# A change to a kernel

A Trainium2 kernel in raw Bass. Each change is traced through the code before it is run; then its result is given, and at the end why.

## The inputs

From the reference program:

~~~python
kernel_name = 'mk_adj_resnorm_d4_adj_r2_aa1e63'
~~~

The reference program's inputs, by name, type and shape:

~~~text
x: float32 [2048, 256]
adj: float32 [2048, 2048]
L0_gnn_W: float32 [8, 256, 32]
L0_gnn_b: float32 [8, 32]
L1_gnn_W: float32 [256, 1024]
L1_gnn_a: float32 [4, 512, 1]
L2_gnn_W1: float32 [512, 256]
L2_gnn_b1: float32 [256]
L2_gnn_W2: float32 [512, 256]
L2_gnn_b2: float32 [256]
L3_gnn_W: float32 [256, 256]
~~~

## The kernel

This version passes the check below. Parts that the changes do not touch are left out, as marked.

~~~python
import math
from contextlib import ExitStack
import concourse.bass as bass
from concourse import mybir
def graph_stack(nc, x_in, xt_in, adj_in, w0_in, b0_in, w1_in, a_in, w2a_in, b1_in, w2b_in, b2_in, w3_in, out):
    F32, F16, BF16 = mybir.dt.float32, mybir.dt.float16, mybir.dt.bfloat16
    ALU, ACT, AX = mybir.AluOpType, mybir.ActivationFunctionType, mybir.AxisListType
    P = 128
    N, D = x_in.shape
    T = N // P
    H, A2 = a_in.shape[0], a_in.shape[1]
    K2 = D // P
    R = 4
    CH = 2 * R * P
    BANKS = CH // P
    SLOTS = 4
    GROUPS = (N // CH) * H
    STEPS = GROUPS * T
    PW = D + 2
    WS = 64.0
    LCAP = 6 * math.log(2.0)
    SLOPE = 0.01
    EPS = 1e-5
    AHEAD = 3
    WARM = 28
    FRONT = 192
    POOL_LOWS = 6
    NL = 16
    LW = N // (NL // 2)
    JH = T // 2
    FIRST_LOADS = (0, 2, 1, 3)
    ctx = ExitStack()
    with ctx:
        def sb(name, shape, dt):
            return ctx.enter_context(nc.sbuf_tensor(name, shape, dt))
        def sem(name):
            return ctx.enter_context(nc.semaphore(name))
# ... lines 38 to 44 left out
        w3 = sb("w3", [P, 2, K2, D], F16)
        rho = sb("rho", [P, 2, CH], F32)
        ring_a = sb("ring_a", [P, SLOTS, CH], F32)
        ring_hl = sb("ring_hl", [P, SLOTS, 2, CH], F16)
        ident = sb("ident", [P, P], F16)
        ident_f = sb("ident_f", [P, P], F32)
        head_of = sb("head_of", [P, H], F32)
        stat = sb("stat", [P, R, 6], F32)
        stat_end = sb("stat_end", [P, 2, 6], F32)
        mv = sb("mv", [P, R, 2], F32)
        veps = sb("veps", [P, R], F32)
        rstd = sb("rstd", [P, R], F32)
        epsv = sb("epsv", [P, 1], F32)
        capv = sb("capv", [P, 1], F32)
        y = sb("y", [P, BANKS, D], F32)
        dsel = sb("dsel", [P, H], F32)
        dcol = sb("dcol", [P, 1], F32)
        held = sb("held", [P, 1], F32)
        total = sb("total", [P, R, D], F32)
        b12 = w0[:, :, :, :].rearrange("p a k f -> p (a k f)").bitcast(F32).rearrange("p (a f) -> p a f", a=2)
        bias0 = y[:, BANKS - 1, :]
        warm = y[:, 0, 0:P // 2].bitcast(F16)
        neghalf = sb("neghalf", [P, T], F32)
        deg = sb("deg", [P, T], F32)
        degp = sb("degp", [P, T], F32)
        dis = sb("dis", [P, T], F32)
        disw = sb("disw", [P, T], F32)
        dis2w = sb("dis2w", [P, T], F32)
        wa = sb("wa", [P, K2, 2, H], F32)
        was = sb("was", [P, 2, K2, 2, H], F16)
        sd = sb("sd", [P, 2, H, T], F32)
        dall = sd[:, 1, :, :].rearrange("p h t -> p t h")
        dmx = sb("dmx", [P, H], F32)
# ... lines 78 to 83 left out
        ps = ctx.enter_context(nc.psum_tensor("ps", [P, 8, 512], F32))
        s_dram = nc.dram_tensor("s_scratch", [H, N], F32, kind="Internal").ap()
        def part(base, words, dt, text, **kw):
            v = base[:, words[0]:words[1]]
            if dt is not F32:
                v = v.bitcast(dt)
            return v.rearrange(text, **kw) if text else v
        LOW = D + 8
        PSET = T * (LOW + D) // 2
        pset = [part(arena, (s * PSET, (s + 1) * PSET), F16, "p (t f) -> p t f", t=T) for s in range(2)]
        own = part(arena, (2 * PSET, 2 * PSET + T * D), F32, "p (t f) -> p t f", t=T)
        hid = part(arena, (2 * PSET + T * D, 2 * PSET + 2 * T * D), F32, "p (t f) -> p t f", t=T)
        STAGES = 4
        SW = JH * LW
        stage = part(arena, (PSET, PSET + STAGES * SW), F32, "p (s w) -> p s w", s=STAGES)
        w1f = part(arena, (PSET + STAGES * SW, PSET + STAGES * SW + K2 * H * D), F32, "p (k h f) -> p k h f", k=K2, h=H)
        o = PSET + STAGES * SW + K2 * H * D
        w1ff = w1f.rearrange("p k h f -> p k (h f)")
        xts = part(arena, (PSET + STAGES * SW, PSET + STAGES * SW + T * D), F32, "p (t c) -> p t c", t=T)
        abc = part(arena, (o, o + H * A2), F32, "p (h s f) -> p h s f", h=H, s=2)
        VW = T * H * PW // 2
        val = [part(arena, (s * VW, (s + 1) * VW), F16, "p (t h f) -> p t h f", t=T, h=H) for s in range(2)]
        a_flat = ring_a[:, :, :].rearrange("p a c -> p (a c)")
        xs = part(a_flat, (0, R * D), F16, "p (s q f) -> p s q f", s=R, q=2)
        w0f = part(a_flat, (R * D, R * D + K2 * D), F32, "p (k f) -> p k f", k=K2)
        w3f = part(a_flat, (R * D + K2 * D, R * D + 2 * K2 * D), F32, "p (k f) -> p k f", k=K2)
        r_flat = rho[:, :, :].rearrange("p a c -> p (a c)")
        w2af = part(r_flat, (0, 4 * D), F32, "p (s k f) -> p k s f", s=2, k=K2)
        w2bf = part(r_flat, (4 * D, 8 * D), F32, "p (s k f) -> p k s f", s=2, k=K2)
        SROWS = H * T
        srow = r_flat[0:SROWS, 0:P]
        prod = part(a_flat, (2 * CH, 2 * CH + H * D), F32, "p (h f) -> p h f", h=H)
        xg = part(y[:, :, :].rearrange("p a f -> p (a f)"), (0, BANKS * D), F16, "p (s q f) -> p s q f", s=BANKS, q=2)
        sd_bank = ps[:, 7, 0:2 * H * T].rearrange("p (t c) -> p t c", t=T)
        xt = ring_hl[:, :, :, :].rearrange("p a b c -> p (a b c)").rearrange("p (t c) -> p t c", t=T)
        ld_x = [sem(f"ld_x{i}") for i in range(R)]
        ld_xt = [sem(f"ld_xt{i}") for i in range(R + 1)]
        ld_adj = [sem(f"ld_adj{i}") for i in range(STAGES)]
        ld_w0 = [sem(f"ld_w0{i}") for i in range(K2)]
        ld_w3, ld_w1, ld_w2a, ld_w2b, ld_a, ld_b, ld_b12 = (sem(n) for n in (
            "ld_w3", "ld_w1", "ld_w2a", "ld_w2b", "ld_a", "ld_b", "ld_b12"))
        s_cast, s_cast_act = sem("s_cast"), sem("s_cast_act")
        s_id0, s_id, s_one, s_nh = sem("s_id0"), sem("s_id"), sem("s_one"), sem("s_nh")
        s_wh, s_wl = sem("s_wh"), sem("s_wl")
        s_w0h, s_w0l = sem("s_w0h"), sem("s_w0l")
        s_prod, s_wa, s_wah, s_was = sem("s_prod"), sem("s_wa"), sem("s_wah"), sem("s_was")
        s_xb = sem("s_xb")
        s_hi, s_lo = sem("s_hi"), sem("s_lo")
        s_warm = sem("s_warm")
        s_tc = [sem(f"s_tc{i}") for i in range(2)]
# ... lines 134 to 138 left out
        s_stat, s_aggr, s_ve, s_rstd, s_norm = (sem(n) for n in ("s_stat", "s_aggr", "s_ve", "s_rstd", "s_norm"))
# ... lines 140 to 151 left out
        s_out = sem("s_out")
        def tiles(eng, lo, hi, body):
            t = lo
            while t % R and t < hi:
                body(t, t % R)
                t += 1
            if hi - t > R:
                with eng.Fori(t // R, hi // R) as r:
                    for u in range(R):
                        body(r * R + u, u)
            else:
                for u in range(t, hi):
                    body(u, u % R)
        def groups(eng, body, after):
            body(0, 0, 0)
            with eng.Fori(0, H - 1) as c:
                body(c * 2 + 1, c, 1)
                body(c * 2 + 2, c + 1, 0)
            body(GROUPS - 1, H - 1, 1)
            after(GROUPS - 1)
        CHUNKS = [(0, 1), (1, 2)] + [(t, t + 2) for t in range(2, T, 2)]
        def xt_loaded(t):
            return ld_xt[t // R + 1 if t else 0], 16
        def cast_done(n):
            if n < STAGES:
                return (s_cast_act if n % 2 else s_cast), n // 2 + 1
            return s_cast_act, n + 1 - STAGES // 2
        def cast_of(n):
            src = stage[:, n % STAGES, :].rearrange("p (j w) -> p j w", j=JH)
            return adj[:, (n % 2) * JH:(n % 2 + 1) * JH, (n // 2) * LW:(n // 2 + 1) * LW], src
        PLACES = {3: {5: [0], 6: [1, 2], 7: [3, 4], 8: [5, 6], **{t: [t - 2] for t in range(9, T)}},
                  4: {6: [0], 7: [1], 8: [2, 3], 9: [4], 10: [5], 11: [6, 7], 12: [8], 13: [9], 14: [10, 11], 15: [12]}}
        TAKES = {3: {5: [0], 6: [1, 2], 7: [3, 4], 8: [5, 6], **{t: [t - 2] for t in range(9, T)}},
                 4: {4: [0], 5: [1], 6: [2, 3], 7: [4], 9: [5], 10: [6, 7], 11: [8], 12: [9], 14: [10, 11], 15: [12]}}
        LEFT = {3: T - 2, 4: T - 3}
        TURN_OVER = T - 1
        def turned(k, t):
            return s_tc[t % 2], 16 * ((k - 1) * T // 2 + t // 2 + 1)
        def prep_bank(k, u):
            return ps[:, 4 + u, :]
        at = bass.ds
        block = ctx.enter_context(nc.Block())
        @block.sync
        def _(sp):
            xr = x_in.rearrange("(t p) d -> p t d", p=P)
            sp.dma_start(xts[:, 0, :], xt_in[:, 0, :]).then_inc(ld_xt[0], 16)
            for r in range(R):
                first = max(r * R, 1)
                sp.dma_start(xts[:, first:(r + 1) * R, :], xt_in[:, first:(r + 1) * R, :]).then_inc(ld_xt[r + 1], 16)
            adj_n = adj_in.rearrange("c h p w -> (c h) p w")
            def load_adj(n):
                if n >= STAGES:
                    sp.wait_ge(*cast_done(n - STAGES))
                sp.dma_start(stage[:, n % STAGES, :], adj_n[n]).then_inc(ld_adj[n % STAGES], 16)
            for n in FIRST_LOADS:
                load_adj(n)
            sp.dma_start(bias0, b0_in.rearrange("(a n) -> a n", a=1).partition_broadcast(P)).then_inc(ld_b, 16)
            def load_x(r):
                sp.dma_start(x[:, r * R:(r + 1) * R, :], xr[:, r * R:(r + 1) * R, :]).then_inc(ld_x[r], 16)
            load_x(0)
            load_adj(4)
            load_x(1)
            load_adj(5)
            sp.wait_ge(s_lo, T)
            sp.dma_start(w1f, w1_in.rearrange("(k p) (h f) -> p k h f", p=P, h=H)).then_inc(ld_w1, 16)
            sp.dma_start(abc.rearrange("p h s f -> p (h s f)"),
                         a_in.rearrange("h f a -> a (h f)").partition_broadcast(P)).then_inc(ld_a, 16)
            load_adj(6)
            load_adj(7)
            load_x(2)
            load_adj(8)
            load_x(3)
            for n in range(9, NL - 2):
                load_adj(n)
            sp.dma_start(part(r_flat, (0, 4 * D), F32, "p (c f) -> p c f", c=4),
                         w2a_in.rearrange("(c p) f -> p c f", p=P)).then_inc(ld_w2a, 16)
            sp.dma_start(part(r_flat, (4 * D, 8 * D), F32, "p (c f) -> p c f", c=4),
                         w2b_in.rearrange("(c p) f -> p c f", p=P)).then_inc(ld_w2b, 16)
            sp.dma_start(w3f, w3_in.rearrange("(k p) f -> p k f", p=P)).then_inc(ld_w3, 16)
            for n in range(NL - 2, NL):
                load_adj(n)
            for t in range(T):
                if t >= 2:
                    sp.wait_ge(*turned(1, t - 2))
                sp.wait_ge(s_lo, T + t + 1)
                sp.dma_start_transpose(xt[:, t, :].rearrange("p (c i) -> p c i", c=2 * K2),
                                       xg[:, t % BANKS, :, :].rearrange("p q f -> p (q f)")).then_inc(s_tc[t % 2], 16)
# ... lines 239 to 241 left out
            def load_rho(h, q):
                sp.dma_start(rho[:, q, :], s_dram[at(h, 1), q * CH:(q + 1) * CH].partition_broadcast(P))\
                  .then_inc(ld_rho[q], 16)
            load_rho(0, 0)
# ... lines 246 to 250 left out
            for k in (2, 3, 4):
                if k > 2:
                    sp.wait_ge(s_w, k * T)
                for t in range(T):
                    if t >= 2:
                        sp.wait_ge(*turned(k, t - 2))
                    if k == 2 and t % R == 0:
                        if t // R < SLOTS - 1:
                            sp.wait_ge(s_mm, (GROUPS - 1) * (T - 1) + T - SLOTS + t // R + 1)
                        else:
                            sp.wait_ge(s_z, GROUPS * BANKS)
                    sp.wait_ge(s_lo, k * T + t + 1)
                    sp.dma_start_transpose(xt[:, t, :].rearrange("p (c i) -> p c i", c=2 * K2),
                                           xs[:, t % R, :, :].rearrange("p q f -> p (q f)")).then_inc(s_tc[t % 2], 16)
            def store(t, u):
                sp.wait_ge(s_norm, t + (3 * T + 1))
                sp.dma_start(out.rearrange("(t p) d -> t p d", p=P)[at(t, 1)].rearrange("a p d -> p (a d)"),
                             x[:, at(t, 1), :].rearrange("p a d -> p (a d)")).then_inc(s_out, 16)
            tiles(sp, 0, T, store)
            sp.wait_ge(s_out, 16 * T)
        LAST_BANKS = [*range(R, BANKS), *range(R)]
        prep_w = {0: w0, 2: w2a, 3: w2b, 4: w3}
        def tile_of(buf, t):
            return buf[:, at(t, 1), :].rearrange("p a f -> p (a f)")
        @block.scalar
        def _(act):
# ... lines 277 to 279 left out
            def w0_hi(kk):
                act.wait_ge(ld_w0[kk], 16)
                nc.scalar.activation(w0[:, 0, kk, :], w0f[:, kk, :], ACT.Copy, scale=WS)\
                  .then_inc(s_wh if kk == K2 - 1 else s_w0h, 1)
            def split_hi(k, t, u, src, ready):
                ready(act)
                if k == 2 and t >= R:
                    act.wait_ge(*turned(2, t - R))
                nc.scalar.activation(xs[:, u, 0, :], tile_of(src, t), ACT.Copy).then_inc(s_hi, 1)
            def take_p(k, t, u):
                act.wait_ge(s_w, t + (k * T + 1))
                b = prep_bank(k, u)
                dst = pset[k % 2][:, at(t, 1), 0:D].rearrange("p a f -> p (a f)")
                src = b[:, D:2 * D] if k in (2, 3) else b[:, 0:D]
                if k == 4:
                    nc.scalar.activation(tile_of(own, t), src, ACT.Copy, scale=dis2w[:, at(t, 1)])
                nc.scalar.activation(dst, src, ACT.Copy, scale=disw[:, at(t, 1)] if k == 4 else 1 / WS)\
                  .then_inc(s_ph, 1)
            def joint(k, src, ready):
                for t in range(AHEAD, T + AHEAD + 1):
                    if t < T:
                        split_hi(k, t, t % R, src, lambda e: ready(e, t))
                    if t - AHEAD > 0:
                        take_p(k, t - AHEAD - 1, (t - AHEAD - 1) % R)
            def w1_hi(kk):
                act.wait_ge(ld_w1, 16)
                ins = nc.scalar.activation(w1[:, 0, kk, :], w1ff[:, kk, :], ACT.Copy, scale=WS)
                if kk == K2 - 1:
                    ins.then_inc(s_wh, 1)
            def turned_hi(lo, hi):
                act.wait_ge(*xt_loaded(lo))
                nc.scalar.activation(xt[:, lo:hi, 0:D], xts[:, lo:hi, :], ACT.Copy).then_inc(s_hi, hi - lo)
            turned_hi(*CHUNKS[0])
            w0_hi(0)
            w0_hi(1)
            for chunk in CHUNKS[1:5]:
                turned_hi(*chunk)
            turned_after = {0: 5, 1: 6, 3: 7, 5: 8}
            for t in range(T):
                take_p(0, t, t % R)
                if t in turned_after:
                    turned_hi(*CHUNKS[turned_after[t]])
            for n, bi in enumerate((b1_in, b2_in)):
                act.dma_start(b12[:, n, :], bi.rearrange("(a n) -> a n", a=1).partition_broadcast(P)).then_inc(ld_b12, 16)
            def cast_n(n):
                act.wait_ge(ld_adj[n % STAGES], (n // STAGES + 1) * 16)
                nc.scalar.activation(*cast_of(n), ACT.Copy).then_inc(s_cast_act, 1)
            def w2_hi():
                for buf, src, s in ((w2a, w2af, ld_w2a), (w2b, w2bf, ld_w2b)):
                    act.wait_ge(s, 16)
                    nc.scalar.activation(buf[:, 0, :, :].rearrange("p k (s f) -> p k s f", s=2), src, ACT.Copy,
                                         scale=WS).then_inc(s_wh, 1)
            def w3_hi():
                act.wait_ge(ld_w3, 16)
                nc.scalar.activation(w3[:, 0, :, :], w3f, ACT.Copy, scale=WS).then_inc(s_wh, 1)
            def was_hi():
                act.wait_ge(s_wa, 4 * K2)
                nc.scalar.activation(was[:, 0], wa[:, :, :, :], ACT.Copy, scale=WS).then_inc(s_wah, 1)
            def gat_hi(t):
                act.wait_ge(s_norm, t + 1)
                if t >= BANKS:
                    act.wait_ge(*turned(1, t - BANKS))
                nc.scalar.activation(xg[:, t % BANKS, 0, :], x[:, t, :], ACT.Copy).then_inc(s_hi, 1)
            for n in (1, 3, 4, 5):
                cast_n(n)
            w1_hi(0)
            w1_hi(1)
            cast_n(6)
            CAST = cast_n
            behind = {0: [(CAST, 7)], 3: [(CAST, 8)], 4: [(CAST, 9)], 5: [(CAST, 10)], 6: [(CAST, 11)], 7: [(CAST, 12)],
                      8: [(CAST, 13)], 9: [(CAST, 14)], 10: [(w2_hi,)], 11: [(CAST, 15)], 12: [(was_hi,)], 13: [(w3_hi,)]}
            for t in range(T):
                gat_hi(t)
                for step, *n in behind.get(t, []):
                    step(*n)
            def rho_exp(h, q):
                act.wait_ge(ld_rho[q], (h + 1) * 16)
                nc.scalar.activation(rho[:, q, :], rho[:, q, :], ACT.Exp, scale=-(1 - SLOPE),
                                     bias=capv[:, :]).then_inc(s_rx, 1)
            def value_hi(t, u):
                for half in range(2):
                    act.wait_ge(s_ht, t * 2 + (half + 1))
                    nc.scalar.activation(
                        val[0][:, at(t, 1), 2 * half:2 * half + 2, 0:D].rearrange("p a h f -> p (a h) f"),
                        ps[:, 2 * u + half, :].rearrange("p (h f) -> p h f", h=2), ACT.Copy, scale=1 / WS)\
                      .then_inc(s_yh, 1)
# ... lines 366 to 377 left out
            def exp_adj(p, h, q, jt):
                if not (isinstance(p, int) and p == 0 and jt < SLOTS):
                    act.wait_ge(s_al, p * T + (jt + 1 - SLOTS))
                act.wait_ge(s_shift, H)
                nc.scalar.activation(ring_a[:, jt % SLOTS, :], adj[:, jt, q * CH:(q + 1) * CH], ACT.Exp,
                                     bias=shift[:, at(h, 1), jt]).then_inc(s_e, 1)
            def att_hi(p, jt):
                act.wait_ge(s_a, p * T + (jt + 1))
                if jt > 3:
                    act.wait_ge(s_mm, p * (T - 1) + (jt - 3))
                elif isinstance(p, int) and p == 0:
                    act.wait_ge(s_ht, 2 * R * (jt + 1))
                elif jt == 3:
                    act.wait_ge(s_z, p * BANKS)
                else:
                    act.wait_ge(s_mm, p * (T - 1) + (jt - 2))
                nc.scalar.activation(ring_hl[:, jt % SLOTS, 0], ring_a[:, jt % SLOTS], ACT.Copy).then_inc(s_ah, 1)
# ... lines 395 to 401 left out
            def scale_attention(p):
                for b in range(BANKS):
                    act.wait_ge(s_rd, p * BANKS + (b + 1))
                    nc.scalar.activation(y[:, b, :], ps[:, b, 0:D], ACT.Copy, scale=rden[:, b:b + 1]).then_inc(s_ev, 1)
            def group(p, h, q):
                first = isinstance(p, int) and p == 0
                for jt in range(T):
                    if first and jt < SLOTS:
                        continue
                    if jt == 4 and not first:
# ... lines 412 to 421 left out
                    if jt == T - 1 and isinstance(p, int) and p == GROUPS - 1:
                        act.wait_ge(s_al, STEPS - SLOTS + 1)
                        for t in range(AHEAD):
                            split_hi(2, t, t, x, lambda e: e.wait_ge(s_norm, t + (T + 1)))
            groups(act, group, lambda p: att_hi(p, T - 1))
            joint(2, x, lambda e, t: e.wait_ge(s_norm, t + (T + 1)))
            for k in (3, 4):
                tiles(act, 0, T, lambda t, u: take_p(k, t, u))
        @block.tensor
        def _(pe):
            TERMS = [(0, 0), (0, 1), (1, 0)]
            def project(k, t, u):
# ... lines 434 to 437 left out
                else:
                    pe.wait_ge(s_lo, t + 1)
                if k == 2 and t < R:
                    pe.wait_ge(s_ev, BANKS * (GROUPS - 1) + 1 + t)
# ... lines 442 to 445 left out
                def xpart(a, kk):
                    return xtt[:, (a * K2 + kk) * P:(a * K2 + kk + 1) * P]
# ... lines 448 to 463 left out
            def agg_step(a, k, it, bank, j, done):
                width = D + 1 if a == 0 else D
                pp = pset[k % 2]
                lhs = adj[:, j, at(it * P, P)]
                nc.tensor.matmul(ps[:, bank, 0:width], lhs, pp[:, j, 0:width], start=(j == 0), stop=False)
                ins = nc.tensor.matmul(ps[:, bank, 0:D], lhs, pp[:, j, LOW:LOW + D], start=False, stop=(j == T - 1))
                if done:
                    ins.then_inc(s_acc, 1)
            def group0(a, k, js):
                if 0 in js and len(js) > 1:
                    order = [(j, it) for it in range(R) for j in js]
                else:
                    order = [(j, it) for j in js for it in range(R)]
                for n, (j, it) in enumerate(order):
                    if n < len(js) or it == 0:
                        pe.wait_ge(s_c, k * T + j + 1)
                    if j == 0 and a > 0:
                        pe.wait_ge(s_sum, (a - 1) * T + T - R + it + 1)
                    agg_step(a, k, it, it, j, j == T - 1)
            def joint(k, a, due, ready=lambda j: None):
                j = 0
                for t in range(T):
                    project(k, t, t % R)
                    while j < due(t):
                        ready(j)
                        group0(a, k, [j])
                        j += 1
                while j < T:
                    ready(j)
                    group0(a, k, [j])
                    j += 1
            def last_tile():
                pe.wait_ge(s_sum, 4 * T - R)
                for b, lo, hi, done in ((R - 1, 0, FRONT, s_accp), (R, FRONT, D, s_acc)):
                    for j in range(T):
                        lhs = adj[:, j, (T - 1) * P:T * P]
                        for half, first in ((0, j == 0), (1, False)):
                            ins = nc.tensor.matmul(ps[:, b, lo:hi], lhs,
                                                   pset[0][:, j, LOW * half + lo:LOW * half + hi],
                                                   start=first, stop=(half == 1 and j == T - 1))
                    ins.then_inc(done, 1)
            def rest(a, knext, ready):
                k = (0, 2, 3, 4)[a]
                def one(t, u):
                    pe.wait_ge(s_sum, t + (a * T - R + 1))
                    for j in range(T):
                        if j % JH == 0:
                            ready(t, u, j // JH)
                        for n in PLACES[knext].get(t, []) if knext in PLACES and j == T - 2 else []:
                            project(knext, n, n % R)
                        agg_step(a, k, t, u, j, j == T - 1)
                one(R, 0)
                if knext in PLACES:
                    for t in range(R + 1, T):
                        one(t, t % R)
                else:
                    tiles(pe, R + 1, T if a < 3 else T - R, one)
                if a == 3:
                    for t in range(T - R, T - 1):
                        one(t, t % R)
                    last_tile()
            def tail(k, a):
                group0(a, k, range(0, 5))
                for n, t in enumerate(range(LEFT[k], T)):
                    project(k, t, t % R)
                    group0(a, k, range(5 + 4 * n, 9 + 4 * n if t < T - 1 else T))
            pe.wait_ge(s_warm, 1)
            for _ in range(WARM):
                nc.tensor.matmul(ps[:, 0, 0:P], warm, warm, start=True, stop=True)
            def columns_cast(j):
                if j == 0:
                    pe.wait_ge(s_one, 1)
                if j % JH == 0:
                    pe.wait_ge(*cast_done(STAGES // 2 + j // JH))
            joint(0, 0, lambda t: max(2 * (t + 3 - T), 0), columns_cast)
            def cast_ready(t, u, half):
                pe.wait_ge(s_cast_act, t + (half + 1 - u % 2 - STAGES // 2))
            rest(0, None, cast_ready)
            def values_half(t, u, half):
                xtt = tile_of(xt, t)
                if not (isinstance(t, int) and t < R):
                    pe.wait_ge(s_yl, t * 2 + (half + 1 - 2 * R))
                steps = [(a, b, kk) for kk in range(K2) for a, b in TERMS]
                for n, (a, b, kk) in enumerate(steps):
                    ins = nc.tensor.matmul(ps[:, 2 * u + half, :], xtt[:, (a * K2 + kk) * P:(a * K2 + kk + 1) * P],
                                           w1[:, b, kk, half * 512:(half + 1) * 512],
                                           start=(n == 0), stop=(n == len(steps) - 1))
                ins.then_inc(s_ht, 1)
            def values(t, u):
                for half in range(2):
                    values_half(t, u, half)
            pe.wait_ge(s_wl, 2)
            pe.wait_ge(s_was, 1)
            shares = [range(0, 3), range(3, 6), range(6, 9), range(9, 11), range(11, 13), range(13, 15)]
            for n, share in enumerate(shares):
                for t in share:
                    project(1, t, t % R)
# ... lines 561 to 573 left out
            def group(p, h, q):
                first = isinstance(p, int) and p == 0
                for jt in range(T):
                    pe.wait_ge(s_al, p * T + (jt + 1))
                    for b in range(BANKS):
                        if isinstance(p, int) and p == GROUPS - 1 and jt == T - 1:
                            b = LAST_BANKS[b]
                        if jt == 0 and first:
                            pe.wait_ge(s_yl, 2 * T - 2 * R + b + 1)
                        if jt == 0 and not first:
                            pe.wait_ge(s_ev, p * BANKS + (b + 1 - BANKS))
                        hi = ring_hl[:, jt % SLOTS, 0, b * P:(b + 1) * P]
                        lo = ring_hl[:, jt % SLOTS, 1, b * P:(b + 1) * P]
                        v_hi, v_lo = (val[s][:, jt, at(h, 1), 0:D + 1 - s].rearrange("p a f -> p (a f)")
                                      for s in range(2))
                        acc = ps[:, b, 0:D + 1]
                        nc.tensor.matmul(acc, hi, v_hi, start=(jt == 0), stop=False)
                        nc.tensor.matmul(ps[:, b, 0:D], hi, v_lo, start=False, stop=False)
                        ins = nc.tensor.matmul(acc, lo, v_hi, start=False, stop=(jt == T - 1))
                        if jt == T - 1:
                            ins.then_inc(s_z, 1)
# ... lines 595 to 602 left out
            def attention_read(j):
                if j == 0:
                    pe.wait_ge(s_ev, BANKS * GROUPS)
# ... lines 606 to 612 left out
        def _(dve):
            def cast_n(n):
                dve.wait_ge(ld_adj[n % STAGES], (n // STAGES + 1) * 16)
                nc.vector.tensor_copy(*cast_of(n)).then_inc(s_cast, 1)
            def split_lo(k, t, u, src):
                dve.wait_ge(s_hi, t + (k * T + 1))
                nc.vector.tensor_sub(xs[:, u, 1, :], tile_of(src, t), xs[:, u, 0, :]).then_inc(s_lo, 1)
            def take(k, t, u):
                b = prep_bank(k, u)
                dve.wait_ge(s_ph, t + ((k - (k > 1)) * T + 1))
                hi = pset[k % 2][:, at(t, 1), 0:D].rearrange("p a f -> p (a f)")
                lo = pset[k % 2][:, at(t, 1), LOW:LOW + D].rearrange("p a f -> p (a f)")
                ot = tile_of(own, t)
                if k in (2, 3):
                    nc.vector.scalar_tensor_tensor(ot, b[:, 0:D], 1 / WS, b12[:, k - 2, :],
                                                   op0=ALU.mult, op1=ALU.add)
                src = b[:, D:2 * D] if k in (2, 3) else b[:, 0:D]
                nc.vector.scalar_tensor_tensor(lo, src, disw[:, at(t, 1)] if k == 4 else 1 / WS, hi,
                                               op0=ALU.mult, op1=ALU.subtract).then_inc(s_c, 1)
            def hold(s, value):
                dve.wait_ge(s, value)
                nc.vector.memset(held[:, :], 0.0)
            def statistics(l, slot):
                nc.vector.bn_stats(stat[:, slot, :], x[:, l - T, :]).then_inc(s_stat, 1)
                hold(s_stat, l + 1)
                nc.vector.bn_aggr(mv[:, slot, :], stat[:, slot, :]).then_inc(s_aggr, 1)
            def normalise(l, slot, xt_, src):
                dve.wait_ge(s_rstd, l + 1)
                nc.vector.tensor_scalar(xt_, src, mv[:, slot, 0:1], rstd[:, slot:slot + 1],
                                        ALU.subtract, ALU.mult).then_inc(s_norm, 1)
            def stages(a, k, t, u):
                q, l = t + a * T, t + (a - 2) * T
                acc, xt_, ot, ht_, tot = ps[:, u, 0:D], tile_of(x, t), tile_of(own, t), tile_of(hid, t), total[:, u, :]
                def first():
                    if a == 0:
                        dve.wait_ge(s_xb, t + 1)
                    dve.wait_ge(s_acc, q + 1)
                    if a == 0:
                        nc.vector.tensor_copy(deg[:, at(t, 1)], ps[:, u, D:D + 1]).then_inc(s_deg, 1)
                        nc.vector.tensor_tensor(tot, acc, xt_, ALU.add).then_inc(s_sum, 1)
                    elif a == 3:
                        nc.vector.scalar_tensor_tensor(ot, acc, dis[:, at(t, 1)], ot, op0=ALU.mult, op1=ALU.add)\
                          .then_inc(s_sum, 1)
                    else:
                        nc.vector.tensor_tensor(ht_ if a == 1 else ot, acc, ot, ALU.add).then_inc(s_sum, 1)
                def relu():
                    dve.wait_ge(s_sum, q + 1)
                    if a == 1:
                        nc.vector.tensor_scalar(ht_, ht_, 0.0, None, ALU.max).then_inc(s_h, 1)
                    elif a == 2:
                        nc.vector.scalar_tensor_tensor(ot, ot, 0.0, ht_, op0=ALU.max, op1=ALU.add).then_inc(s_u, 1)
                def residual():
                    if a == 2:
                        dve.wait_ge(s_u, t + 1)
                    else:
                        dve.wait_ge(s_sum, q + 1)
                    nc.vector.scalar_tensor_tensor(tot, ot, 0.0, xt_, op0=ALU.max, op1=ALU.add).then_inc(s_v, 1)
                def stats():
                    if a == 0:
                        dve.wait_ge(s_sum, q + 1)
                    else:
                        dve.wait_ge(s_v, l + 1)
                    nc.vector.bn_stats(stat[:, u, :], tot).then_inc(s_stat, 1)
                def aggregate_stats():
                    hold(s_stat, q + 1)
                    nc.vector.bn_aggr(mv[:, u, :], stat[:, u, :]).then_inc(s_aggr, 1)
# ... lines 679 to 686 left out
                def split():
                    if t < R:
                        dve.wait_ge(*turned(k - 1, t + T - R))
                    else:
                        dve.wait_ge(*turned(k, t - R))
                    if a == 1:
                        dve.wait_ge(s_h, t + 1)
                        nc.vector.tensor_scalar(xs[:, u, 0, :], ht_, 0.0, None, ALU.max).then_inc(s_hi, 1)
                    else:
                        nc.vector.tensor_scalar(xs[:, u, 0, :], tot, mv[:, u, 0:1], rstd[:, u:u + 1],
                                                ALU.subtract, ALU.mult).then_inc(s_hi, 1)
# ... lines 698 to 715 left out
            def last_sums():
# ... lines 717 to 719 left out
                for n, (lo, hi) in enumerate(((0, FRONT), (FRONT, D))):
                    s_done, s_s, s_r = ((s_accp, s_sump, s_vp), (s_acc, s_sum, s_v))[n]
                    dve.wait_ge(s_done, (1, 4 * T)[n])
                    ot, tot = own[:, t, lo:hi], total[:, u, lo:hi]
                    nc.vector.scalar_tensor_tensor(ot, ps[:, u + n, lo:hi], dis[:, t:t + 1], ot,
                                                   op0=ALU.mult, op1=ALU.add).then_inc(s_s, 1)
                    dve.wait_ge(s_s, (1, 4 * T)[n])
                    nc.vector.scalar_tensor_tensor(tot, ot, 0.0, x[:, t, lo:hi], op0=ALU.max, op1=ALU.add)\
                      .then_inc(s_r, 1)
                    dve.wait_ge(s_r, (1, 2 * T)[n])
# ... lines 730 to 733 left out
            def other_sums(a, k, fill={}):
                def one(t, u):
                    early, late_ = stages(a, k, t, u)[0], stages(a, k, t - 1, (u - 1) % R)[1]
                    if isinstance(t, int) and t == R:
                        late_ = []
                    if isinstance(t, int) and t in fill:
                        late_ += fill[t]
                    for n in range(max(len(early), len(late_))):
                        for st in early[n:n + 1] + late_[n:n + 1]:
                            st()
                def whole(t):
                    early, late_ = stages(a, k, t, t % R)
                    before = stages(a, k, t - 1, (t - 1) % R)[1] if a == 2 and R < t <= TURN_OVER else []
                    for n in range(max(len(early), len(before))):
                        for st in early[n:n + 1] + before[n:n + 1]:
                            st()
# ... lines 750 to 753 left out
                    if a == 2 and t >= TURN_OVER:
                        for st in late_:
                            st()
                peeled = T - R if k is not None else 1
                for t in range(R, R + peeled):
                    if k in TAKES:
                        whole(t)
                    else:
                        one(t, t % R)
                tiles(dve, R + peeled, T if k is not None else T - R, one)
                if k is None:
                    for t in range(T - R, T - 1):
                        one(t, t % R)
# ... lines 767 to 771 left out
            def sum_products(n):
                dve.wait_ge(s_prod, n + 1)
                heads = slice(2 * (n % 2), 2 * (n % 2) + 2)
                nc.vector.reduce_sum(wa[:, n // 4, n // 2 % 2, heads], prod[:, heads], axis=AX.X).then_inc(s_wa, 1)
            def turned_lo(lo, hi):
                dve.wait_ge(s_hi, hi)
                nc.vector.tensor_sub(xt[:, lo:hi, D:2 * D], xts[:, lo:hi, :], xt[:, lo:hi, 0:D]).then_inc(s_lo, hi - lo)
            turned_lo(*CHUNKS[0])
            for kk, hi_made, lo_made in ((0, s_w0h, s_w0l), (1, s_wh, s_wl)):
                dve.wait_ge(hi_made, 1)
                nc.vector.scalar_tensor_tensor(w0[:, 1, kk, :], w0f[:, kk, :], WS, w0[:, 0, kk, :],
                                               op0=ALU.mult, op1=ALU.subtract).then_inc(lo_made, 1)
            for chunk in CHUNKS[1:4]:
                turned_lo(*chunk)
            casts_after = {9: 0, 12: 2}
            for t in range(T):
                take(0, t, t % R)
                if t in casts_after:
                    cast_n(casts_after[t])
            def weight_lo(n, buf, src, halves=range(K2)):
                dve.wait_ge(s_wh, n + 1)
                for kk in halves:
                    hi, lo = buf[:, 0, kk, :], buf[:, 1, kk, :]
                    if n in (2, 3):
                        hi, lo = (v.rearrange("p (s f) -> p s f", s=2) for v in (hi, lo))
                    ins = nc.vector.scalar_tensor_tensor(lo, src[:, kk], WS, hi, op0=ALU.mult, op1=ALU.subtract)
                if kk == K2 - 1:
                    ins.then_inc(s_wl, 1)
            def was_lo():
                dve.wait_ge(s_wah, 1)
                nc.vector.scalar_tensor_tensor(was[:, 1], wa[:, :, :, :], WS, was[:, 0],
                                               op0=ALU.mult, op1=ALU.subtract).then_inc(s_was, 1)
            fill = {t: [lambda t=t: sum_products(t - R)] for t in range(R, R + 4 * K2)}
            fill[8].append(lambda: weight_lo(1, w1, w1ff, [0]))
            fill[9].append(lambda: weight_lo(1, w1, w1ff, [1]))
            fill[13] = [was_lo]
            lines = [stages(0, 1, t, t) for t in range(R)]
# ... lines 809 to 817 left out
            def value_lo(t, u):
                for half in range(2):
                    dve.wait_ge(s_yh, t * 2 + (half + 1))
                    hi, lo = (val[s][:, at(t, 1), 2 * half:2 * half + 2, 0:D].rearrange("p a h f -> p (a h) f")
                              for s in range(2))
                    nc.vector.scalar_tensor_tensor(lo, ps[:, 2 * u + half, :].rearrange("p (h f) -> p h f", h=2),
                                                   1 / WS, hi, op0=ALU.mult, op1=ALU.subtract).then_inc(s_yl, 1)
            value_lo(0, 0)
            nc.vector.memset(val[0][:, :, :, D], float(H)).then_inc(s_ones, 1)
            value_lo(1, 1)
            dve.wait_ge(s_w, 2 * T)
            nc.vector.tensor_scalar(sd[:, :, :, :].rearrange("p s h t -> p t (s h)"), sd_bank, 1 / WS, None,
                                    ALU.mult).then_inc(s_c, T)
            dve.wait_ge(s_c, 2 * T)
            nc.vector.reduce_max(dmx[:, :], dall[:, :, :].rearrange("p t h -> p h t"), axis=AX.X).then_inc(s_dmx, 1)
            value_lo(2, 2)
            dve.wait_ge(s_dmb, 1)
            nc.vector.tensor_scalar(bias_b[:, :], dmb[:, :], -SLOPE, None, ALU.mult).then_inc(s_bias, 1)
            nc.vector.tensor_scalar(bias_g[:, :], dmb[:, :], -(1 - SLOPE), LCAP, ALU.mult, ALU.add).then_inc(s_bias, 1)
            dve.wait_ge(s_bias, 2)
# ... lines 838 to 846 left out
            dve.wait_ge(s_sr, 1)
            nc.vector.tensor_scalar(srow, srow, dcol[0:SROWS, :], 0.0, ALU.add, ALU.max).then_inc(s_cap, 1)
            value_lo(R - 1, R - 1)
            tiles(dve, R, T - 2 * R, value_lo)
            dve.wait_ge(s_gam, H)
            def weights(p, h, q, jt):
                if jt == 0:
                    dve.wait_ge(s_rx, p + 1)
                dve.wait_ge(s_e, p * T + (jt + 1))
                a = ring_a[:, jt % SLOTS, :]
                nc.vector.scalar_tensor_tensor(a, rho[:, q, :], gam[:, at(h, 1), jt], a, op0=ALU.max, op1=ALU.mult)\
                  .then_inc(s_a, 1)
            def att_lo(p, jt):
                dve.wait_ge(s_ah, p * T + (jt + 1))
                nc.vector.tensor_sub(ring_hl[:, jt % SLOTS, 1], ring_a[:, jt % SLOTS], ring_hl[:, jt % SLOTS, 0])\
                  .then_inc(s_al, 1)
# ... lines 863 to 869 left out
            def invert_sums(p, banks):
                for b in banks:
                    dve.wait_ge(s_z, p * BANKS + (b + 1))
                    nc.vector.reciprocal(rden[:, b:b + 1], ps[:, b, D:D + 1]).then_inc(s_rd, 1)
# ... lines 874 to 886 left out
            def chunk_statistics(q, it):
                if it == 0:
                    dve.wait_ge(s_add, 32 * (GROUPS - 1))
                if it == BANKS:
                    dve.wait_ge(s_ev, BANKS * GROUPS)
                statistics(T + it, it % R)
            def chunk_normalise(it):
                normalise(T + it, it % R, x[:, it, :], x[:, it, :])
            def group(p, h, q):
                first, last = (isinstance(p, int) and p == n for n in (0, GROUPS - 1))
                for jt in range(T):
                    if not (first and jt < SLOTS):
                        weights(p, h, q, jt)
                        if jt == 3 and not first:
                            invert_sums(p - 1, range(R))
                        if jt > 0:
                            att_lo(p, jt - 1)
                        else:
                            att_lo(p - 1, T - 1)
                        if jt == 3 and not first:
                            invert_sums(p - 1, range(R, BANKS))
                    if last and 7 <= jt < 6 + BANKS:
# ... lines 909 to 911 left out
            def end(p):
                att_lo(p, T - 1)
                chunk_normalise(BANKS - 2)
                chunk_statistics(0, BANKS - 1)
                take_attention(p, 1, LAST_BANKS)
            groups(dve, group, end)
            dve.wait_ge(ld_b12, 32)
            for t in range(T):
# ... lines 920 to 924 left out
                if t == 0:
                    dve.wait_ge(s_lo, 2 * T + POOL_LOWS)
                if t + POOL_LOWS < T:
                    split_lo(2, t + POOL_LOWS, (t + POOL_LOWS) % R, x)
# ... lines 929 to 931 left out
            other_sums(2, 4)
            first_sums(3, None)
            other_sums(3, None)
        @block.gpsimd
        def _(pool):
            nc.gpsimd.memset(warm, 0.0).then_inc(s_warm, 1)
            nc.gpsimd.memset(ident[:, :], 0.0).then_inc(s_id0, 1)
            nc.gpsimd.memset(pset[0][:, :, D:D + 1], 1.0).then_inc(s_one, 1)
            pool.wait_ge(s_id0, 1)
            nc.gpsimd.affine_select(out=ident[:, :], in_=ident[:, :], compare_op=ALU.not_equal, fill=1.0, base=0,
                                    pattern=[[-1, P]], channel_multiplier=1).then_inc(s_id, 1)
            nc.gpsimd.memset(neghalf[:, :], -0.5).then_inc(s_nh, 1)
            nc.gpsimd.memset(epsv[:, :], EPS).then_inc(s_nh, 1)
            nc.gpsimd.memset(capv[:, :], LCAP).then_inc(s_nh, 1)
            pool.wait_ge(s_id, 1)
            nc.gpsimd.tensor_copy(ident_f[:, :], ident[:, :]).then_inc(s_idf, 1)
            nc.gpsimd.memset(head_of[:, :], 1.0).then_inc(s_hs, 1)
            pool.wait_ge(s_hs, 1)
            nc.gpsimd.affine_select(out=head_of[:, :], in_=head_of[:, :], compare_op=ALU.is_ge, fill=0.0, base=0,
                                    pattern=[[-T, H]], channel_multiplier=1).then_inc(s_hs, 1)
            pool.wait_ge(s_hs, 2)
            nc.gpsimd.affine_select(out=head_of[:, :], in_=head_of[:, :], compare_op=ALU.is_ge, fill=0.0, base=T - 1,
                                    pattern=[[T, H]], channel_multiplier=-1).then_inc(s_hs, 1)
            pool.wait_ge(s_nh, 3)
            pool.wait_ge(s_lo, CHUNKS[4][0])
            for lo, hi in CHUNKS[4:]:
                pool.wait_ge(s_hi, hi)
                nc.gpsimd.tensor_sub(xt[:, lo:hi, D:2 * D], xts[:, lo:hi, :], xt[:, lo:hi, 0:D]).then_inc(s_lo, hi - lo)
            pool.wait_ge(ld_b, 16)
            for t in range(T):
                pool.wait_ge(ld_x[t // R], 16)
                nc.gpsimd.tensor_tensor(x[:, t, :], x[:, t, :], bias0, ALU.add).then_inc(s_xb, 1)
            def product(n):
                if n == 0:
                    pool.wait_ge(ld_w1, 16)
                    pool.wait_ge(ld_a, 16)
                heads = slice(2 * (n % 2), 2 * (n % 2) + 2)
                if n >= 2:
                    pool.wait_ge(s_wa, n - 1)
                nc.gpsimd.tensor_tensor(prod[:, heads], w1f[:, n // 4, heads], abc[:, heads, n // 2 % 2, :], ALU.mult)\
                  .then_inc(s_prod, 1)
            def inv_std(l, slot):
                pool.wait_ge(s_aggr, l + 1)
                nc.gpsimd.tensor_tensor(veps[:, slot:slot + 1], mv[:, slot, 1:2], epsv[:, :], ALU.add).then_inc(s_ve, 1)
                pool.wait_ge(s_ve, l + 1)
                nc.gpsimd.tensor_tensor(rstd[:, slot:slot + 1], veps[:, slot:slot + 1], neghalf[:, 0:1], ALU.pow)\
                  .then_inc(s_rstd, 1)
            def prep_lo(k, t, u, src):
                pool.wait_ge(s_hi, t + (k * T + 1))
                to = xg[:, t % BANKS] if k == 1 else xs[:, u]
                nc.gpsimd.tensor_sub(to[:, 1, :], tile_of(src, t), to[:, 0, :]).then_inc(s_lo, 1)
            for t in range(T + 2):
                if t < T:
                    inv_std(t, t % R)
                if t >= 2:
                    prep_lo(1, t - 2, (t - 2) % R, x)
                if 0 <= t - 2 < 4 * K2:
                    product(t - 2)
            pool.wait_ge(s_dmx, 1)
            nc.gpsimd.partition_all_reduce(dmb[:, :], dmx[:, :], P, bass.bass_isa.ReduceOp.max).then_inc(s_dmb, 1)
            pool.wait_ge(s_deg, T)
            nc.gpsimd.tensor_scalar(degp[:, :], deg[:, :], 1.0, None, ALU.add).then_inc(s_degp, 1)
            pool.wait_ge(s_degp, 1)
            nc.gpsimd.tensor_tensor(dis[:, :], degp[:, :], neghalf[:, :], ALU.pow).then_inc(s_dis, 1)
            pool.wait_ge(s_dis, 1)
            nc.gpsimd.tensor_scalar(disw[:, :], dis[:, :], 1 / WS, None, ALU.mult).then_inc(s_disw, 1)
            pool.wait_ge(s_disw, 1)
            nc.gpsimd.tensor_tensor(dis2w[:, :], disw[:, :], dis[:, :], ALU.mult).then_inc(s_disw, 1)
            for p in range(GROUPS - 1):
                for half in range(2):
                    pool.wait_ge(s_ev, p * BANKS + (half + 1) * R)
                    first = (p % 2) * BANKS + half * R
                    nc.gpsimd.dma_start(x[:, first:first + R, :], y[:, half * R:(half + 1) * R, :], accum_op=ALU.add)\
                      .then_inc(s_add, 16)
            for t in range(T, T + BANKS - 1):
                inv_std(t, t % R)
            for t in range(POOL_LOWS):
                if t == R - 1:
                    inv_std(T + BANKS - 1, R - 1)
                prep_lo(2, t, t % R, x)
            tiles(pool, T + BANKS, 2 * T, inv_std)
            tiles(pool, 0, T, lambda t, u: prep_lo(3, t, u, hid))
            def norm_and_last_lo(t, u):
                inv_std(t + 2 * T, u)
                prep_lo(4, t, u, x)
            tiles(pool, 0, T, norm_and_last_lo)
            tiles(pool, 3 * T, 4 * T, inv_std)
_ORDER = ["x", "adj", "L0_gnn_W", "L0_gnn_b", "L1_gnn_W", "L1_gnn_a", "L2_gnn_W1", "L2_gnn_b1", "L2_gnn_W2",
          "L2_gnn_b2", "L3_gnn_W"]
def kernel(**inputs):
# ... lines 1022 to 1036 left out
    for k in (_ORDER[0], "x_turned", *_ORDER[1:]):
        a = np.ascontiguousarray(host[k])
        arrays[f"in_{k}"] = a
        args.append(nc.dram_tensor(f"in_{k}", a.shape, _mybir.dt.from_np(a.dtype), kind="ExternalInput").ap())
    args.append(nc.dram_tensor("out_x", host["x"].shape, _mybir.dt.float32, kind="ExternalOutput").ap())
    graph_stack(nc, *args)
    r = run_bass_kernel_spmd(nc, [arrays], core_ids=[0])
    return r.results[0]["out_x"]
~~~

## The check

Each version is built for the chip and then run in the instruction-level simulator with its race detector on. The run must end, and the outputs must be finite and agree with the reference within bounds. A version can fail by a data race, a semaphore race, a deadlock, NaN or inf, wrong values, a read of memory that it has not written, or a refusal by the build. The simulator fills memory that was never written with NaN and refuses most reads of bytes that still belong to an earlier tile.

## Change 1, to the kernel above

~~~diff
--- before.py
+++ after.py
@@ -62,7 +62,6 @@
         held = sb("held", [P, 1], F32)
         total = sb("total", [P, R, D], F32)
         b12 = w0[:, :, :, :].rearrange("p a k f -> p (a k f)").bitcast(F32).rearrange("p (a f) -> p a f", a=2)
-        bias0 = y[:, BANKS - 1, :]
         warm = y[:, 0, 0:P // 2].bitcast(F16)
         neghalf = sb("neghalf", [P, T], F32)
         deg = sb("deg", [P, T], F32)
@@ -104,6 +103,7 @@
         VW = T * H * PW // 2
         val = [part(arena, (s * VW, (s + 1) * VW), F16, "p (t h f) -> p t h f", t=T, h=H) for s in range(2)]
         a_flat = ring_a[:, :, :].rearrange("p a c -> p (a c)")
+        bias0 = part(a_flat, (3 * CH, 3 * CH + D), F32, None)
         xs = part(a_flat, (0, R * D), F16, "p (s q f) -> p s q f", s=R, q=2)
         w0f = part(a_flat, (R * D, R * D + K2 * D), F32, "p (k f) -> p k f", k=K2)
         w3f = part(a_flat, (R * D + K2 * D, R * D + 2 * K2 * D), F32, "p (k f) -> p k f", k=K2)
@@ -117,7 +117,7 @@
         sd_bank = ps[:, 7, 0:2 * H * T].rearrange("p (t c) -> p t c", t=T)
         xt = ring_hl[:, :, :, :].rearrange("p a b c -> p (a b c)").rearrange("p (t c) -> p t c", t=T)
         ld_x = [sem(f"ld_x{i}") for i in range(R)]
-        ld_xt = [sem(f"ld_xt{i}") for i in range(R + 1)]
+        ld_xt = [sem(f"ld_xt{i}") for i in range(6)]
         ld_adj = [sem(f"ld_adj{i}") for i in range(STAGES)]
         ld_w0 = [sem(f"ld_w0{i}") for i in range(K2)]
         ld_w3, ld_w1, ld_w2a, ld_w2b, ld_a, ld_b, ld_b12 = (sem(n) for n in (
@@ -169,9 +169,10 @@
                 body(c * 2 + 2, c + 1, 0)
             body(GROUPS - 1, H - 1, 1)
             after(GROUPS - 1)
-        CHUNKS = [(0, 1), (1, 2)] + [(t, t + 2) for t in range(2, T, 2)]
+        CHUNKS = [(0, 1), (1, 2), (2, 4), (4, 5), (5, 6)] + [(t, t + 2) for t in range(6, T, 2)]
+        XT_LOADS = [(0, 1), (1, 4), (4, 6), (6, 8), (8, 12), (12, 16)]
         def xt_loaded(t):
-            return ld_xt[t // R + 1 if t else 0], 16
+            return ld_xt[next(n for n, (lo, hi) in enumerate(XT_LOADS) if lo <= t < hi)], 16
         def cast_done(n):
             if n < STAGES:
                 return (s_cast_act if n % 2 else s_cast), n // 2 + 1
@@ -194,10 +195,8 @@
         @block.sync
         def _(sp):
             xr = x_in.rearrange("(t p) d -> p t d", p=P)
-            sp.dma_start(xts[:, 0, :], xt_in[:, 0, :]).then_inc(ld_xt[0], 16)
-            for r in range(R):
-                first = max(r * R, 1)
-                sp.dma_start(xts[:, first:(r + 1) * R, :], xt_in[:, first:(r + 1) * R, :]).then_inc(ld_xt[r + 1], 16)
+            for n, (lo, hi) in enumerate(XT_LOADS):
+                sp.dma_start(xts[:, lo:hi, :], xt_in[:, lo:hi, :]).then_inc(ld_xt[n], 16)
             adj_n = adj_in.rearrange("c h p w -> (c h) p w")
             def load_adj(n):
                 if n >= STAGES:
@@ -210,8 +209,8 @@
                 sp.dma_start(x[:, r * R:(r + 1) * R, :], xr[:, r * R:(r + 1) * R, :]).then_inc(ld_x[r], 16)
             load_x(0)
             load_adj(4)
+            load_adj(5)
             load_x(1)
-            load_adj(5)
             sp.wait_ge(s_lo, T)
             sp.dma_start(w1f, w1_in.rearrange("(k p) (h f) -> p k h f", p=P, h=H)).then_inc(ld_w1, 16)
             sp.dma_start(abc.rearrange("p h s f -> p (h s f)"),
@@ -312,9 +311,9 @@
             turned_hi(*CHUNKS[0])
             w0_hi(0)
             w0_hi(1)
-            for chunk in CHUNKS[1:5]:
+            for chunk in CHUNKS[1:6]:
                 turned_hi(*chunk)
-            turned_after = {0: 5, 1: 6, 3: 7, 5: 8}
+            turned_after = {0: 6, 1: 7, 3: 8, 5: 9}
             for t in range(T):
                 take_p(0, t, t % R)
                 if t in turned_after:
@@ -346,8 +345,8 @@
             w1_hi(1)
             cast_n(6)
             CAST = cast_n
-            behind = {0: [(CAST, 7)], 3: [(CAST, 8)], 4: [(CAST, 9)], 5: [(CAST, 10)], 6: [(CAST, 11)], 7: [(CAST, 12)],
-                      8: [(CAST, 13)], 9: [(CAST, 14)], 10: [(w2_hi,)], 11: [(CAST, 15)], 12: [(was_hi,)], 13: [(w3_hi,)]}
+            behind = {0: [(CAST, 7)], 2: [(CAST, 8)], 3: [(CAST, 9)], 4: [(CAST, 10)], 5: [(CAST, 11)], 6: [(CAST, 12)],
+                      7: [(CAST, 13)], 9: [(CAST, 14)], 10: [(CAST, 15)], 11: [(w2_hi,)], 12: [(was_hi,)], 13: [(w3_hi,)]}
             for t in range(T):
                 gat_hi(t)
                 for step, *n in behind.get(t, []):
@@ -535,7 +534,7 @@
                     pe.wait_ge(s_one, 1)
                 if j % JH == 0:
                     pe.wait_ge(*cast_done(STAGES // 2 + j // JH))
-            joint(0, 0, lambda t: max(2 * (t + 3 - T), 0), columns_cast)
+            joint(0, 0, lambda t: 0, columns_cast)
             def cast_ready(t, u, half):
                 pe.wait_ge(s_cast_act, t + (half + 1 - u % 2 - STAGES // 2))
             rest(0, None, cast_ready)
@@ -781,9 +780,9 @@
                 dve.wait_ge(hi_made, 1)
                 nc.vector.scalar_tensor_tensor(w0[:, 1, kk, :], w0f[:, kk, :], WS, w0[:, 0, kk, :],
                                                op0=ALU.mult, op1=ALU.subtract).then_inc(lo_made, 1)
-            for chunk in CHUNKS[1:4]:
+            for chunk in CHUNKS[1:5]:
                 turned_lo(*chunk)
-            casts_after = {9: 0, 12: 2}
+            casts_after = {7: 0, 10: 2}
             for t in range(T):
                 take(0, t, t % R)
                 if t in casts_after:
@@ -953,14 +952,16 @@
             nc.gpsimd.affine_select(out=head_of[:, :], in_=head_of[:, :], compare_op=ALU.is_ge, fill=0.0, base=T - 1,
                                     pattern=[[T, H]], channel_multiplier=-1).then_inc(s_hs, 1)
             pool.wait_ge(s_nh, 3)
-            pool.wait_ge(s_lo, CHUNKS[4][0])
-            for lo, hi in CHUNKS[4:]:
+            pool.wait_ge(s_lo, CHUNKS[5][0])
+            for lo, hi in CHUNKS[5:]:
                 pool.wait_ge(s_hi, hi)
                 nc.gpsimd.tensor_sub(xt[:, lo:hi, D:2 * D], xts[:, lo:hi, :], xt[:, lo:hi, 0:D]).then_inc(s_lo, hi - lo)
             pool.wait_ge(ld_b, 16)
-            for t in range(T):
+            def add_b0(t):
                 pool.wait_ge(ld_x[t // R], 16)
                 nc.gpsimd.tensor_tensor(x[:, t, :], x[:, t, :], bias0, ALU.add).then_inc(s_xb, 1)
+            for t in range(2 * R):
+                add_b0(t)
             def product(n):
                 if n == 0:
                     pool.wait_ge(ld_w1, 16)
@@ -987,6 +988,8 @@
                     prep_lo(1, t - 2, (t - 2) % R, x)
                 if 0 <= t - 2 < 4 * K2:
                     product(t - 2)
+                if R <= t < T - R:
+                    add_b0(t + R)
             pool.wait_ge(s_dmx, 1)
             nc.gpsimd.partition_all_reduce(dmb[:, :], dmx[:, :], P, bass.bass_isa.ReduceOp.max).then_inc(s_dmb, 1)
             pool.wait_ge(s_deg, T)
~~~

### Trace

1. The diff, hunk by hunk.
 - `bias0` leaves `y[:, BANKS - 1, :]` for `a_flat` words 3*CH to 3*CH+D.
 - `ld_xt` becomes 6 semaphores; `CHUNKS` is recut; `XT_LOADS` is new; `xt_loaded` searches it.
 - SP loads `xts` by `XT_LOADS`; `load_adj(5)` goes before `load_x(1)`.
 - ACT runs `CHUNKS[1:6]` up front and has a new `turned_after`; `behind` moves casts 8 to 15 and `w2_hi`.
 - PE: `joint(0, 0, lambda t: 0, columns_cast)`.
 - DVE: `CHUNKS[1:5]`, `casts_after = {7: 0, 10: 2}`.
 - Pool: `CHUNKS[5:]` after a wait for `CHUNKS[5][0]`; `add_b0` for tiles 0..7 before the main loop, the rest inside it.

2. Sizes. `groups` needs GROUPS = 2H, so N = 2*CH = 2048 and T = 16. Halves of 512 words hold two heads, so D = 256, K2 = 2, H = 4. BANKS = 8, JH = 8, LW = 256.

3. Does the new `bias0` overlap a neighbour? In `a_flat` of 4096 words: `xs` 0..1024, `w0f` 1024..1536, `w3f` 1536..2048, `prod` 2048..3072, `bias0` 3072..3328. It starts exactly where `prod` ends and lies in ring slot 3. `part(..., F32, None)` returns a [128, 256] slice, the same shape as before. The DMA and Pool operands are SBUF fp32. The name is defined after `a_flat`, and its printed uses come later. There is no overlap among the preparation buffers.

4. Who overwrites slot 3 while Pool may still read the bias? The first writer printed is `exp_adj(0, ..., 3)`, which waits `s_shift` at H. The last reader is `add_b0(15)`, at Pool loop t = 11. Does `s_shift` imply it? The producer of `s_shift` is in left-out lines, but Pool itself must issue `partition_all_reduce` after its whole loop. The data behind it also follows from `s_w` 2T, all 16 projections of normalised x, and DVE's `dve.wait_ge(s_xb, t + 1)` for t = 15. DVE's `bias_b`, `bias_g` come after `s_dmb`. The attention shifts are built from those scores, so the write follows the last read.

5. Does `bias0` have its bytes in time? SP issues the load with `ld_b` += 16 and Pool has `pool.wait_ge(ld_b, 16)` before the first `add_b0`. The full 16 means landed, as the Trainium skill's DMA page states. The old reason for adding every tile early was `gat_hi(7)` writing xg slot 7 over the bias; that alias is gone.

6. Chunks. The list is (0,1),(1,2),(2,4),(4,5),(5,6),(6,8),(8,10),(10,12),(12,14),(14,16), ten entries. ACT runs index 0, then 1..5, then 6,7,8,9 after `take_p` 0,1,3,5: all ten, in order. DVE takes 0 and 1..4, tiles up to 6. Pool waits `s_lo` 6 and takes 5..9. The increments of `s_lo` sum to 16, and Pool's begin only after DVE's six, so no threshold can be met by a mixed set.

7. Loads against chunks. `XT_LOADS`: (1,2) and (2,4) are in load 1 (1..4); (4,5),(5,6) in load 2; (6,8) in load 3; (8,10),(10,12) in load 4; (12,14),(14,16) in load 5. No chunk straddles two loads, so waiting on `lo` alone is enough. Each load has its own semaphore and six exist. Growth by one semaphore is small.

8. Start-up circular waits. PE `project(0, 8)` needs `s_lo` 9, which Pool's (8,10) gives after ACT's chunk 6, behind `take_p(0)`, which needs project 0. Tile 10 needs `take_p(1)`, tile 12 `take_p(3)`, tile 14 `take_p(5)`; each is at least eight tiles behind the projection it feeds. With four prep banks PE needs takes up to t-4: for tile 14 that is take 10, later than 5. Part of `project` is left out, but nothing here points forward.

9. DVE casts at 7 and 10 wait only `ld_adj[0]` and `ld_adj[2]` at 16, issued first on SP without a wait. PE now starts group0 after all projections: j = 0 waits `s_one` and `cast_done(2)` = `s_cast` 2, j = 8 waits `cast_done(3)` = `s_cast_act` 2. Those cover n = 0,2 for rows 0..7 and n = 1,3 for rows 8..15, columns 0..511. Aggregation uses banks 0..3, projection 4..7. `s_c` j+1 still gates each j.

10. SP reorder. `load_adj(5)` waits `s_cast_act` 1, ACT's `cast_n(1)` after all sixteen `take_p(0)`. Does any of those need x? They need `s_w`, fed by `s_lo`, whose Pool part precedes every `ld_x` wait. So `load_x(1)` is late but issued. `sp.wait_ge(s_lo, T)` still guards `w1f` over `xts`.

11. Moved casts. PE tile t in `rest(0)` needs casts up to 2*(t//2)+1. Tile 8 needs 8 and 9, behind gat 2 and 3. Tile 10 needs 10, 11 behind 4, 5. Tile 12 needs 12, 13 behind 6, 7. Tile 14 needs 14, 15 behind 9, 10. Each gat precedes the tile it serves. The ACT order stays 4..15, so counts in `cast_ready` hold: t = 4, half 0 gives 3, meaning casts 1, 3, 4.

12. `gat_hi(8)` waits `turned(1, 0)`, and SP transposes only after `load_adj(15)`, which needs cast 11. Cast 11 is behind gat 5, before gat 8. `load_adj(14)` needs cast 10, behind gat 4. This closes.

13. `w2_hi` moves behind gat 11. It and cast 15 do not depend on each other: the w2 loads are issued before `load_adj(14)`. `s_wh` order stays w0, w1, w2a, w2b, w3. DVE's matching `weight_lo(2)` is in left-out lines; the printed `fill` holds only w1 parts and `was_lo` at 13. `was_hi` stays behind gat 12, and DVE normalises tile 12 before `was_lo` in the same late list.

14. Pool loop against DVE. `add_b0(t + R)` runs at loop t = 4..11, tiles 8..15; with 0..7 before, all 16. DVE `first(8)` needs `s_xb` 9, loop 4: `inv_std(4)` needs aggregate 5, `prep_lo(1, 2)` needs gat 2, `product(2)` needs `s_wa` 1 from DVE at tile 4. All precede tile 8 on DVE. Middle: `first(12)` needs loop 8: `inv_std(8)`, gat 6, `product(6)` with `s_wa` 5 from DVE tile 8. Last: `first(15)` needs loop 11: aggregate 12, gat 9, and product 9 does not exist. The slack is four tiles, so a first(t) interleaved with the late stages of t-1 is safe.

15. `ld_x` in that loop: loop 4 waits `ld_x[2]`, after `load_adj(6)` and (7), needing casts 2 and 3. Loop 8 waits `ld_x[3]`, after `load_adj(8)`, needing cast 4. All come before any gat on ACT or DVE's sums. DVE's per-tile `s_xb` wait also covers its later reads and the in-place normalise.

16. Weighing. No fault was found. The riskiest new access is Pool reading `bias0` in ring_a slot 3 late in its loop; `act.wait_ge(s_shift, H)` closes it, with `dve.wait_ge(s_xb, t + 1)` for the late adds. What remains is the left-out producer of `s_shift` and the unseen waits. The forecast is a pass.

Verdict before the run: it passes the check (chance of passing: 90 in 100).

### Result

The version passed the check.

## Why change 1 passed

A near version failed with a data race:

~~~text
RaceCondition: Single-core race (core 0)
WRITE(y) without proper synchronization with prior op READ(y) which is Pool instruction #66, but this WRITE is only synchronized with Pool instructions through #58.
Prior Instruction I-8502 :  PL TensorTensor wait:S[ld_x3]>=16 out=[dt.float32@x_set+3072:[[4096, 128], [1, 256]]] in=[dt.float32@x_set+3072:[[4096, 128], [1, 256]], dt.float32@y_set+1792:[[2048, 128], [1, 256]]] op=AluOpType.add  update:S[s_xb]++1
Current Instruction I-490 : ACT Activation wait:S[s_norm]>=8 out=[dt.float16@y_set+3584:[[4096, 128], [1, 256]]] in=[dt.float32@x_set+1792:[[4096, 128], [1, 256]], 0, 1, 0] func=ActivationFunctionType.Copy  update:S[s_hi]++1
~~~

From that version to this one:

~~~diff
--- before.py
+++ after.py
@@ -63,5 +63,4 @@
         total = sb("total", [P, R, D], F32)
         b12 = w0[:, :, :, :].rearrange("p a k f -> p (a k f)").bitcast(F32).rearrange("p (a f) -> p a f", a=2)
-        bias0 = y[:, BANKS - 1, :]
         warm = y[:, 0, 0:P // 2].bitcast(F16)
         neghalf = sb("neghalf", [P, T], F32)
@@ -105,4 +104,5 @@
         val = [part(arena, (s * VW, (s + 1) * VW), F16, "p (t h f) -> p t h f", t=T, h=H) for s in range(2)]
         a_flat = ring_a[:, :, :].rearrange("p a c -> p (a c)")
+        bias0 = part(a_flat, (3 * CH, 3 * CH + D), F32, None)
         xs = part(a_flat, (0, R * D), F16, "p (s q f) -> p s q f", s=R, q=2)
         w0f = part(a_flat, (R * D, R * D + K2 * D), F32, "p (k f) -> p k f", k=K2)
~~~

The change runs the bias adds for tiles 8 to 15 inside Pool's main loop, so `bias0` has to survive much longer.

The message shows what happens if it stays in `y[:, BANKS - 1, :]`. ACT I-490 writes fp16 offset 3584, which is fp32 word 1792, the start of the old bias. It is `gat_hi(7)`, waiting `s_norm` 8. I-8502 is the add for tile 12 (x offset 3072 = 12*256) and reads that word. `s_norm` 8 reaches back only to `inv_std(7)`, in Pool loop 7, while `add_b0(12)` runs in loop 8. Nothing orders that read before the write. In the passing kernel all sixteen adds stood before Pool's first `inv_std`, so `s_norm` covered them.

This version puts `bias0` at `(3 * CH, 3 * CH + D)` of `a_flat`, words 3072 to 3328. `prod` ends at 3072, and `gat_hi` writes `xg`, which stays in `y`. The next user of those words is the exponential into ring slot 3, behind `act.wait_ge(s_shift, H)`. DVE's shift preparation waits `s_dmb`, whose producer Pool issues after the loop, and DVE waits `s_xb` for each tile. That `s_shift` carries this order rests on left-out lines, though the clean run supports it.

The deciding rule comes from the message: a compute engine's write must be synchronised with every prior read of the same bytes by another compute engine.

On a chip. No chip run of this version is shown, and a pass in the simulator leaves that open.

The trace in hindsight. The forecast was right. Steps 3 to 5 decided it, and step 5 names the `gat_hi(7)` alias that the near version hit. Step 13 is false in "the printed `fill` holds only w1 parts and `was_lo` at 13": `fill` also holds `sum_products(t - R)` for t = 4 to 11, eight entries, which step 14 itself uses. Step 1 is also false in "`behind` moves casts 8 to 15 and `w2_hi`": cast 14 stays behind `gat_hi(9)`, so only casts 8 to 13, cast 15 and `w2_hi` move; step 11 places it rightly. The other counts hold on recount: ten chunks, six loads, `s_xb` 9 at loop 4, and `add_b0(15)` at loop 11. Step 4 rests on left-out lines for the producer of `s_shift` and for the first slot-3 call, step 8 partly on `project`, and step 13 on the unseen `weight_lo(2)`. The pass settles these doubts for the simulator only.

To carry over. When reads of a shared constant are moved later into a loop, find the next writer of every buffer aliased to its bytes and check that this writer's wait covers the last moved read, not just the earlier ones.
